# A change to a kernel

A Trainium2 kernel in raw Bass. Each change is traced through the code before it is run; then its result is given, and at the end why.

## The inputs

From the reference program:

~~~python
kernel_name = 'mk_flamingo_gated_d1_seqx_r4_b1c8b3'
~~~

The reference program's inputs, by name, type and shape:

~~~text
x: float32 [16, 128, 512]
ctx_512: float32 [16, 128, 128]
g_xattn: float32 [1]
g_ffn: float32 [1]
L0_ffn_w_gate: float32 [2048, 512]
L0_ffn_w_up: float32 [2048, 512]
L0_ffn_w_down: float32 [512, 2048]
~~~

## The kernel

This version passes the check below. Parts that the changes do not touch are left out, as marked.

~~~python
from contextlib import ExitStack
import concourse.bass as bass
from concourse import mybir
F32 = mybir.dt.float32
BF16 = mybir.dt.bfloat16
ALU = mybir.AluOpType
ACT = mybir.ActivationFunctionType
AX_X = mybir.AxisListType.X
P = 128
NB = 16
E = 512
NKV, G, D = 8, 4, 16
NH = NKV * G
HALF = NH // 2
ROWS = 2 * D
SLOT = 32
QUARTERS = 4
LEAD = 7
CHUNK = 4
I = 2048
NC = I // P
NJ = E // P
UB = 4
NU = NB // UB
UT = UB * P
T8 = P // NC
NG = UT // T8
NCH = 12
GS = 3
CH = 2048
EPS = 1e-5
MAGIC = 12582912.0
C_E = float(E) ** -0.5
C_I = float(I) ** -0.5
QMAX = 127.0
class Index:
    def __init__(self, reg, const, stride=1):
        self.reg, self.const, self.stride = reg, const, stride
    def __add__(self, k):
        return Index(self.reg, self.const + k, self.stride)
    def times(self, m, add=0):
        if self.reg is None:
            return m * self.const + add
        return self.reg * (m * self.stride) + (m * self.const + add)
def reach(eng, sem, value):
    if not isinstance(value, int) or value > 0:
        eng.wait_ge(sem, value)
def reach_apart(eng, past, *pairs):
    values = [v if isinstance(v, int) else eng.to_reg(v) for _, v in pairs]
    eng.wait_ge(past, 1)
    for (sem, _), v in zip(pairs, values):
        reach(eng, sem, v)
def flamingo_block(nc, x, k_t, v, w, gates, ident, had, had16, g_mask, g_mask_t, t_mask, out):
    with ExitStack() as ctx:
        def sb(name, shape, dt):
            return ctx.enter_context(nc.sbuf_tensor(name, shape, dt))
        sems = {}
        def sem(name):
            if name not in sems:
                sems[name] = ctx.enter_context(nc.semaphore(name))
            return sems[name]
        ps = ctx.enter_context(nc.psum_tensor("ps", [P, 8, 512], F32))
        x_all = sb("x_all", [P, NB, E], F32)
        wst = sb("wst", [P, 25600], F32)
        reg = sb("reg", [P, 16384], F32)
# ... lines 66 to 69 left out
        def w_chunk(c):
            return wst[:, bass.ds(c * CH + 1024, CH)]
        def w_half(c, h):
            return wst[:, bass.ds(c * CH + (1024 + h * (CH // 2)), CH // 2)]
        def t_chunk(c):
            return tern[:, bass.ds(c * CH, CH)]
        at = [0]
        def carve(cols):
            at[0] += cols
            return reg[:, at[0] - cols:at[0]]
# ... lines 80 to 96 left out
        X = wst[:, 12288:20480].rearrange("p (g c t) -> p g c t", g=NG, c=NC)
        q1_t = wst[:, 20480:21504].bitcast(BF16).rearrange("p (j t) -> p j t", j=NJ)
        gs = [wst[:, 21504 + 512 * i:22016 + 512 * i] for i in range(GS)]
        q_int = wst[:, 23040:23552]
        xn, bf, xn_t = (wst[:, 23552 + 512 * i:24064 + 512 * i] for i in range(3))
        s_row = wst[:, 25088:25600]
        Y = reg[:, 0:8192].rearrange("p (g a) -> p g a", g=NG)
        Z = reg[:, 8192:16384].rearrange("p (g a) -> p g a", g=NG)
        q_z = reg[:, 0:4096].bitcast(BF16).rearrange("p (g a) -> p g a", g=NG)
        q2_t = reg[:, 8192:12288].bitcast(BF16).rearrange("p (c t) -> p c t", c=NC)
        q2_last = wst[:, 12288:16384].bitcast(BF16).rearrange("p (c t) -> p c t", c=NC)
        below = scratch4k[:, :].bitcast(BF16)
        ident_f = sb("ident_f", [P, P], F32)
        ident_b = sb("ident_b", [P, P], BF16)
        had_f = sb("had_f", [P, P], F32)
        had16_f = sb("had16_f", [P, P], F32)
        ones_f = sb("ones_f", [P, P], F32)
        gm = sb("gm", [P, NG + 3 * (P // T8)], F32)
        gmt = sb("gmt", [NG, UB, P], F32)
        t8m = sb("t8m", [P, T8], F32)
# ... lines 117 to 133 left out
        q_sc = diag[0:NG, :].rearrange("g (c t) -> g c t", c=NC)
        m8u = sb("m8u", [P, T8], F32)
        q_b = sb("q_b", [P, 512], BF16)
        su = sb("su", [NG, 2, T8], F32)
        mz = sb("mz", [P, NG], F32)
        cz = sb("cz", [NG, 6, T8], F32)
        z_sc = sb("z_sc", [P, NG], F32)
        f_sel = sb("f_sel", [P, UB, T8], F32)
        f_tok = sb("f_tok", [P, UB], F32)
        C_BANKS = 2
        M_BANK = ps[:, 7, 0:256].bitcast(BF16)
        FIRST_TURN, FIRST_HAD, SECOND_TURN = (2, 5, 8, 11), (4, 6, 9, 12), (6, 9, 12, 15)
        LAST_DVE, LAST_ACT, LAST_POOL = (0, 3, 5), (1, 7), (2, 4, 6)
        TURN_BANKS, LAST_BANKS = (4, 5), (4, 5, 0, 1)
        FRONTS = {13: (0,), 14: (1,), 15: (2, 3)}
        FIRST_BANKS = (1, 4)
        G_BANKS = (0, 2)
        U_BANKS = (1, 3, 6)
        T_BANK = ps[:, 7, :]
        O_BANK = ps[:, 6, :]
        block = ctx.enter_context(nc.Block())
        def attention(step, middle=None):
            for b in range(-4, 17):
                step(b, "sums" if 1 <= b <= 6 else "ternary" if 7 <= b <= 12 else None)
                if b == 6 and middle:
                    middle()
        def exists(n):
            return 0 <= n < NB
        @block.sync
        def _(sp):
            def load_keys(c):
                for kv in range(NKV):
                    i, a = kv % 4, kv // 4
                    sp.dma_start(kpad[c % 2][32 * i + D * a:32 * i + D * a + D, :, a, :],
                                 k_t.rearrange("(d k) (b t) -> k d b t", k=NKV, b=NB)[kv, :, CHUNK * c:CHUNK * c + CHUNK, :]
                                 ).then_inc(sem(f"k_in{c % 2}"), 16)
            def load_values(c):
                sp.dma_start(v_raw.rearrange("p (b n) -> p b n", b=CHUNK),
                             v[CHUNK * c:CHUNK * c + CHUNK].rearrange("b t n -> t b n")).then_inc(sem("v_in"), 16)
            def load_x(c):
                sp.dma_start(x_all[:, 4 * c:4 * c + 4, :],
                             x[4 * c:4 * c + 4].rearrange("b t e -> t b e")).then_inc(sem(f"x_in{c}"), 16)
            sp.dma_start(x_all[:, 0, :], x[0]).then_inc(sem("x_zero"), 16)
            sp.dma_start(ident_f[:, :], ident).then_inc(sem("ident_in"), 16)
            sp.wait_ge(sem("k_zero"), 1)
            load_keys(0)
            sp.dma_start(x_all[:, 1:4, :], x[1:4].rearrange("b t e -> t b e")).then_inc(sem("x_in0"), 16)
            load_values(0)
            for dst, src in ((graw, gates), (had_f, had), (had16_f, had16), (t8m, t_mask)):
                sp.dma_start(dst[:, :], src).then_inc(sem("const_in"), 16)
            sp.dma_start(gm[:, :], g_mask).then_inc(sem("const_in"), 16)
            sp.dma_start(gmt[:, :, :], g_mask_t).then_inc(sem("const_in"), 16)
            sp.wait_ge(sem("k_zero"), 2)
            load_keys(1)
            load_x(1)
            sp.wait_ge(sem("v_set"), 1)
            load_values(1)
            load_x(2)
            load_x(3)
            for c in (2, 3):
                sp.wait_ge(sem("cols_done"), QUARTERS * CHUNK * (c - 1))
                load_keys(c)
                sp.wait_ge(sem("v_set"), c)
                load_values(c)
            def store(u):
                for tb in range(UB):
                    reach_apart(sp, sem("x_zero"), (sem("out_done"), u.times(UB, tb + 1)))
                    sp.dma_start(out[u.times(UB, tb)], x_all[:, u.times(UB, tb), :]).then_inc(sem("stored"), 16)
            with sp.Fori(0, NU) as i:
                store(Index(i, 0))
            sp.wait_ge(sem("stored"), 16 * NB)
# ... lines 205 to 218 left out
            def rsqrt(n, ready, done, par):
                reach(pool, sem(ready), n.times(1, 1))
                pool.tensor_tensor(rstd[:, par:par + 1], ve[:, par:par + 1], mhalf[:, :],
                                   ALU.pow).then_inc(sem(done), 1)
            def rsqrt_q(n):
                if not exists(n):
                    return
                pool.wait_ge(sem("ve_done"), n + 1)
                pool.tensor_tensor(rstd[:, n % 2:n % 2 + 1], ve[:, n % 2:n % 2 + 1], mhalf[:, :],
                                   ALU.pow).then_inc(sem("rs_done"), 1)
            def place_values(c):
                pool.wait_ge(sem("v_in"), 16 * (c + 1))
                reach(pool, sem("pv_done"), 2 * CHUNK * (c - 1))
                pool.tensor_copy(v_pad[c % 2][:, :, :, 0:D].rearrange("p b k d -> p (b k) d"),
                                 v_raw.rearrange("p (m d) -> p m d", d=D)).then_inc(sem("v_set"), 1)
# ... lines 234 to 251 left out
            def add_attention(n, kvh):
                if not exists(n):
                    return
                pool.wait_ge(sem("fin_done"), 2 * n + kvh + 1)
                xv = x_all[:, n, :].rearrange("p (d h) -> p d h", d=D)[:, :, HALF * kvh:HALF * kvh + HALF]
                pool.tensor_tensor(xv, xv, att[kvh], ALU.add).then_inc(sem(f"x1_done{kvh}"), 1)
            def step(b, weights):
                split_max(b + 1)
                add_attention(b - 1, 0)
                add_attention(b - 1, 1)
                rsqrt_q(b + 4)
                if b in (-1, 0, 4, 8):
                    place_values((b + 4) // 4)
                for tb in FRONTS.get(b, ()):
                    rsqrt(Index(None, tb), "f_ve", "f_rs", 2)
            attention(step)
            def rsqrt4(u):
                for tb in range(UB):
                    rsqrt(Index(u.reg, UB * u.const + tb, UB) if u.reg is not None else Index(None, UB * u.const + tb),
                          "f_ve", "f_rs", 2)
            def scale(u, pieces=range(8)):
                reach(pool, sem("c_sc"), u.times(1, 1))
                for p in pieces:
                    z = Z[:, 8 * p:8 * p + 8, :]
                    sc = z_sc[:, 8 * p:8 * p + 8].unsqueeze(2).broadcast_to([P, 8, P])
                    pool.tensor_tensor(z, z, sc, ALU.mult).then_inc(sem("z_scaled"), 1)
# ... lines 278 to 282 left out
        def _(pe):
# ... lines 284 to 287 left out
            def strip(i):
                return slice(32 * i, 32 * i + ROWS)
# ... lines 290 to 329 left out
            def turn_out(n, kvh):
# ... lines 331 to 344 left out
                for g in range(G):
                    last = pe.transpose(T_BANK[:, P * g:P * g + P], o_t[kvh][:, P * g:P * g + P], ident_f[:, :])
                last.then_inc(sem("to_done"), 1)
            def turn_max(n):
                if not exists(n):
# ... lines 350 to 355 left out
                for g in range(G):
                    last = pe.transpose(M_BANK[:, P * g:P * g + P], m_parts[:, P * g:P * g + P], ident_b[:, :])
                last.then_inc(sem("tm_done"), 1)
            def turn_queries(n):
                if not exists(n):
# ... lines 361 to 366 left out
                for j in range(NJ):
                    last = pe.transpose(T_BANK[:, P * j:P * j + P], q_norm[n % 2][:, P * j:P * j + P], ident_f[:, :])
                last.then_inc(sem("tq_done"), 1)
            def step(b, weights):
                quarter(b, 0)
# ... lines 372 to 385 left out
            def middle():
                pe.wait_ge(sem("abs_done"), 2 * NCH)
                pe.wait_ge(sem("qt_done"), 10)
                pe.matmul(T_BANK[:, 0:2 * NCH], ones_f[:, :], part[:, :], start=True, stop=True).then_inc(sem("wsum_pe"), 1)
            def first_turn(n, xn=xn):
                reach(pe, sem("f_b2"), n.times(2, 2))
                reach(pe, sem("f_xt"), n.times(1))
                for j in range(NJ):
                    last = pe.transpose(ps[:, 0, P * j:P * j + P], xn[:, P * j:P * j + P], ident_f[:, :])
                last.then_inc(sem("f_t1"), 1)
            def first_had(n, bank=1):
                reach(pe, sem("f_xt"), n.times(1, 1))
                reach(pe, sem("f_qf"), n.times(1, 0 if bank == 1 and n.reg is not None else -1))
                for j in range(NJ):
                    last = pe.matmul(ps[:, bank, P * j:P * j + P], xn_t[:, P * j:P * j + P], had_f[:, :],
                                     start=True, stop=True)
                last.then_inc(sem("f_h"), 1)
            def second_turn(n, tb):
                reach(pe, sem("f_qb"), n.times(1, 1))
                reach(pe, sem("f_q1"), n.times(1))
                for j in range(NJ):
                    pe.transpose(ps[:, 2, 64 * j:64 * j + 64].bitcast(BF16), q_b[:, P * j:P * j + P], ident_b[:, :])
# ... lines 408 to 416 left out
            def batch(u, tb):
                return Index(u.reg, UB * u.const + tb, UB)
            def quantise_input(u, step):
                for tb in range(UB):
                    if step == FIRST_TURN[tb]:
                        first_turn(batch(u, tb))
                    if step == FIRST_HAD[tb]:
                        first_had(batch(u, tb))
                    if step == SECOND_TURN[tb]:
                        second_turn(batch(u, tb), tb)
            def gate_up(u, chain=None):
                reach(pe, sem("f_q1"), u.times(UB, UB))
                reach(pe, sem("f_sg"), u.times(UB, UB))
                reach(pe, sem("f_su"), u.times(1, 1))
                for ob in range(NC):
                    for m, name, banks, used in ((0, "g_done", G_BANKS, "gs_done"), (1, "u_done", U_BANKS, "h_done")):
                        n = len(banks)
                        if ob >= n:
                            pe.wait_ge(sem(used), u.times(NC, ob + 1 - n))
                        elif chain is not None and banks[ob] > 5:
                            pe.wait_ge(sem("z_out"), chain.times(16, 16))
                        for j in range(NJ):
                            last = pe.matmul(ps[:, banks[ob % n], :], tern_gu[:, m, j, P * ob:P * ob + P],
                                             q1_t[:, j, :], start=(j == 0), stop=(j == NJ - 1))
                        last.then_inc(sem(name), 1)
                    if chain is not None and ob >= 12:
                        turn(chain, ob - 12)
                    if chain is not None and ob == 2:
                        reach_apart(pe, sem("ones_set"),
                                    (sem("mz_done"), chain.times(4, 4)),
                                    (sem("y_out"), chain.times(16, 16)))
                        pe.transpose(ps[0:NG, 4, 0:P], mz[:, :], ident_f[:, :]).then_inc(sem("c_t1"), 1)
                    if chain is not None and ob == 5:
                        chain_back(chain)
            def chain_back(u):
                reach_apart(pe, sem("ones_set"), (sem("c_qs"), u.times(2, 2)))
                pe.transpose(ps[:, 5, 0:NG], diag[0:NG, :], ident_f[0:NG, 0:NG])
                for tb in range(UB):
                    last = pe.matmul(ps[:, 5, NG + T8 * tb:NG + T8 * tb + T8], gmt[:, tb, :], cz[:, 4, :],
                                     start=True, stop=True)
                last.then_inc(sem("c_t2"), 1)
            def transform(u, nxt):
                reach(pe, sem("h_done"), u.times(NC, NC))
                for s in range(17):
                    if s < 16:
                        if s > 1:
                            pe.wait_ge(sem("y_out"), u.times(16, s - 1))
                        for k in range(4):
                            last = pe.matmul(ps[:, 4 + s % 2, P * k:P * k + P],
                                             X[:, 4 * s + k, :, :].rearrange("p c t -> p (c t)"), had_f[:, :],
                                             start=True, stop=True)
                        last.then_inc(sem("a2_done"), 1)
                    if s > 0:
                        reach(pe, sem("y_out"), u.times(16, s))
                        if s > 2:
                            pe.wait_ge(sem("z_out"), u.times(16, s - 2))
                        elif s == 1:
                            pe.wait_ge(sem("su_kept"), u.times(1, 1))
                        pe.matmul(ps[:, 6 + (s - 1) % 2, :], had16_f[:, :],
                                  Y[:, 4 * s - 4:4 * s, :].rearrange("p g a -> p (g a)"),
                                  start=True, stop=True).then_inc(sem("b2_done"), 1)
                    if nxt is not None:
                        quantise_input(nxt, s)
            def turn(u, p, banks=TURN_BANKS):
                if p == 0:
                    reach(pe, sem("c_rd"), u.times(1, 1))
                reach(pe, sem("rounded"), u.times(8, p + 1))
                if p >= len(banks):
                    pe.wait_ge(sem("q2_done"), u.times(8, p + 1 - len(banks)))
                for k in range(8):
                    last = pe.transpose(ps[:, banks[p % len(banks)], 64 * k:64 * k + 64].bitcast(BF16),
                                        q_z[:, 8 * p + k, :], ident_b[:, :])
                last.then_inc(sem("t3_done"), 1)
            def down(u, tb, q2_t):
                reach(pe, sem("q2_done"), u.times(8, 2 * tb + 2))
                if tb > 1:
                    pe.wait_ge(sem("out_done"), u.times(UB, tb - 1))
                for c in range(NC):
                    last = pe.matmul(ps[:, 6 + tb % 2, :], q2_t[:, c, P * tb:P * tb + P], tern_d[:, c, :],
                                     start=(c == 0), stop=(c == NC - 1))
                last.then_inc(sem("d_done"), 1)
            def project(u):
                turn(u, 4)
                reach(pe, sem("h_done"), u.times(NC, 2 * NC - 1))
                down(u, 0, q2_t)
                turn(u, 5)
                turn(u, 6)
                down(u, 1, q2_t)
                turn(u, 7)
                down(u, 2, q2_t)
                down(u, 3, q2_t)
            def project_last(u):
                for p in range(4):
                    turn(u, p, LAST_BANKS)
                for tb in range(UB):
                    down(u, tb, q2_last)
                    for p in (2 * tb + 4, 2 * tb + 5):
                        if p < 8:
                            turn(u, p, LAST_BANKS)
# ... lines 516 to 518 left out
                if tb + 1 < UB:
                    first_turn(Index(None, tb + 1), xn_first[tb + 1])
                second_turn(Index(None, tb - 1), tb - 1)
            second_turn(Index(None, UB - 1), UB - 1)
            pe.wait_ge(sem("oev_done"), 2 * NB)
            pe.wait_ge(sem("fin_done"), 2 * NB)
            pe.wait_ge(sem("tern_done"), NCH)
            pe.wait_ge(sem("odd_done"), 2 * NCH)
            gate_up(Index(None, 0))
            with pe.Fori(0, NU - 1) as i:
                transform(Index(i, 0), Index(i, 1))
                gate_up(Index(i, 1), Index(i, 0))
                project(Index(i, 0))
            last_u = Index(None, NU - 1)
            transform(last_u, None)
            pe.wait_ge(sem("mz_done"), last_u.times(4, 5))
            pe.transpose(ps[0:NG, 4, 0:P], mz[:, :], ident_f[:, :]).then_inc(sem("c_t1"), 1)
            chain_back(last_u)
            project_last(last_u)
        @block.scalar
        def _(act):
            act.wait_ge(sem("ident_in"), 16)
            act.copy(ident_b[:, :], ident_f[:, :]).then_inc(sem("identb_set"), 1)
            def exp(n, j):
                if not exists(n):
                    return
                c = QUARTERS * n + j
                act.wait_ge(sem("cols_done"), c + 1)
                reach(act, sem("pv_done"), 2 * n + j // 2 - 1)
                bank = C_BANKS + 2 * (j % 2)
                act.activation(probs[:, 2 * j:2 * j + 2, :], ps[:, bank:bank + 2, :], ACT.Exp,
                               scale=D ** -0.5).then_inc(sem("exp_done"), 1)
            def copy_out(n, kvh):
                if not exists(n):
                    return
                act.wait_ge(sem("pv_done"), 2 * n + kvh + 1)
                reach(act, sem("to_done"), 2 * n + kvh - 1)
                act.copy(o_t[kvh], O_BANK).then_inc(sem("oev_done"), 1)
            def copy_max(n):
                if not exists(n):
                    return
                act.wait_ge(sem("tm_done"), n + 1)
                reach(act, sem("cols_done"), QUARTERS * (n - 1))
                act.copy(m_t[n % 2], M_BANK).then_inc(sem("mt_done"), 1)
            def copy_queries(n):
                if not exists(n):
                    return
                act.wait_ge(sem("tq_done"), n + 1)
                reach(act, sem("cols_done"), QUARTERS * (n - 2))
                act.copy(q_t[n % 3], T_BANK).then_inc(sem("qt_done"), 1)
            PLACES = (1, 2, 3, 3)
            def pieces(b, weights, place):
                for k, at in enumerate(PLACES):
                    if weights and at == place:
                        piece(b, weights, k)
# ... lines 574 to 618 left out
            def feed_first(n):
                reach(act, sem("f_t1"), n.times(1, 1))
                reach(act, sem("f_h"), n.times(1))
                act.copy(xn_t, ps[:, 0, :]).then_inc(sem("f_xt"), 1)
            def feed_second(n, tb):
                reach(act, sem("f_t2"), n.times(1, 1))
                act.copy(q1_t[:, :, P * tb:P * tb + P],
                         ps[:, 2, 0:256].bitcast(BF16).rearrange("p (j t) -> p j t", j=NJ)).then_inc(sem("f_q1"), 1)
                act.copy(s_row[:, P * tb:P * tb + P], ps[:, 3, 0:P]).then_inc(sem("f_sg"), 1)
            act.wait_ge(sem("mhalf_set"), 2)
            attention(step)
            def silu(u, ob):
                reach(act, sem("gs_done"), u.times(NC, ob + 1))
                g = gs[ob % GS]
                act.activation(g, g, ACT.Silu).then_inc(sem("silu_done"), 1)
            def batch(u, tb):
                return Index(u.reg, UB * u.const + tb, UB)
            def input_pieces(u, s):
                for tb in range(UB):
                    if s == FIRST_TURN[tb]:
                        feed_first(batch(u, tb))
                    if s == SECOND_TURN[tb]:
                        feed_second(batch(u, tb), tb)
            def evacuate(u, nxt):
                for s in range(18):
                    if s < 16:
                        reach(act, sem("a2_done"), u.times(16, s + 1))
                        act.copy(Y[:, 4 * s:4 * s + 4, :].rearrange("p g a -> p (g a)"),
                                 ps[:, 4 + s % 2, :]).then_inc(sem("y_out"), 1)
                    if 0 < s < 17:
                        reach(act, sem("b2_done"), u.times(16, s))
                        act.copy(Z[:, 4 * s - 4:4 * s, :].rearrange("p g a -> p (g a)"),
                                 ps[:, 6 + (s - 1) % 2, :]).then_inc(sem("z_out"), 1)
                    if nxt is not None:
                        input_pieces(nxt, s)
            def turned(u, p, q2_t, banks=TURN_BANKS):
                if p == 0 and u.reg is not None:
                    reach(act, sem("rounded"), u.times(8, 4))
                reach(act, sem("t3_done"), u.times(8, p + 1))
                act.copy(q2_t[:, :, 64 * p:64 * p + 64].rearrange("p c (g t) -> p g c t", g=8),
                         ps[:, banks[p % len(banks)], :].bitcast(BF16).rearrange("p (g c t) -> p g c t", g=8, c=NC)
                         ).then_inc(sem("q2_done"), 1)
            for tb in range(UB):
                if 0 < tb < UB - 1:
                    feed_first(Index(None, tb + 1))
                feed_second(Index(None, tb), tb)
            for ob in range(NC):
                silu(Index(None, 0), ob)
            with act.Fori(0, NU - 1) as i:
                evacuate(Index(i, 0), Index(i, 1))
                for ob in range(NC):
                    silu(Index(i, 1), ob)
                    if ob >= 12:
                        turned(Index(i, 0), ob - 12, q2_t)
                for p in range(4, 8):
                    turned(Index(i, 0), p, q2_t)
                act.wait_ge(sem("d_done"), Index(i, 0).times(UB, UB))
            last_u = Index(None, NU - 1)
            evacuate(last_u, None)
            act.wait_ge(sem("c_sc"), NU)
            for p, then in zip(LAST_ACT, ((0, 1), (2, 3, 4, 5, 6, 7))):
                for g in range(8 * p, 8 * p + 8):
                    last = act.activation(Z[:, g, :], Z[:, g, :], ACT.Copy, scale=z_sc[:, g:g + 1])
                last.then_inc(sem("last_act"), 1)
                for q in then:
                    turned(last_u, q, q2_last, LAST_BANKS)
        @block.vector
        def _(dve):
# ... lines 687 to 697 left out
            def statistics(n, names, par):
                dve.bn_stats(st[:, :], x_all[:, n.times(1), :]).then_inc(sem(names[0]), 1)
                reach_apart(dve, sem("tanh_done"), (sem(names[0]), n.times(1, 1)))
                dve.bn_aggr(mv[:, par, :], st[:, :]).then_inc(sem(names[1]), 1)
                dve.wait_ge(sem(names[1]), n.times(1, 1))
                dve.tensor_scalar(ve[:, par:par + 1], mv[:, par, 1:2], EPS, None, ALU.add).then_inc(sem(names[2]), 1)
            def normalise(n, dst, rs, done, par):
                dve.wait_ge(sem(rs), n.times(1, 1))
                dve.tensor_scalar(dst, x_all[:, n.times(1), :], mv[:, par, 0:1], rstd[:, par:par + 1],
                                  ALU.subtract, ALU.mult).then_inc(sem(done), 1)
            def statistics_q(n):
                if not exists(n):
# ... lines 710 to 714 left out
                par = n % 2
                dve.bn_stats(st[:, :], x_all[:, n, :]).then_inc(sem("bn_done"), 1)
                dve.wait_ge(sem("bn_done"), n + 1)
                dve.bn_aggr(mv[:, par, :], st[:, :]).then_inc(sem("mv_done"), 1)
                dve.wait_ge(sem("mv_done"), n + 1)
                dve.tensor_scalar(ve[:, par:par + 1], mv[:, par, 1:2], EPS, None, ALU.add).then_inc(sem("ve_done"), 1)
            def normalise_q(n):
                if not exists(n):
                    return
                par = n % 2
                dve.wait_ge(sem("rs_done"), n + 1)
                reach(dve, sem("tq_done"), n - 1)
                dve.tensor_scalar(q_norm[par].rearrange("p (m a d) -> p m a d", a=2, d=D),
                                  x_all[:, n, :].rearrange("p (d a m) -> p m a d", d=D, a=2),
                                  mv[:, par, 0:1], rstd[:, par:par + 1], ALU.subtract, ALU.mult).then_inc(sem("qn_done"), 1)
            def maximum(n, k):
                if not exists(n):
# ... lines 732 to 739 left out
            def finish(n, kvh):
# ... lines 741 to 747 left out
                dve.scalar_tensor_tensor(att[kvh], t[:, 0:D, :], tg[:, 0:1], r_sum[:, kvh, :].unsqueeze(1).broadcast_to([P, D, HALF]),
                                         ALU.mult, ALU.mult).then_inc(sem("fin_done"), 1)
            def step(b, weights):
                maximum(b + 1, 3)
# ... lines 752 to 770 left out
            def middle():
                dve.wait_ge(sem("wsum_pe"), 1)
                dve.tensor_reduce(wsum[:, :], T_BANK[:, 0:2 * NCH].rearrange("p (m c) -> p m c", m=3),
                                  AX_X, ALU.add).then_inc(sem("wsum_done"), 1)
                dve.wait_ge(sem("wsum_done"), 1)
                dve.tensor_scalar(wsc[:, :], wsum[:, :], 1.0 / (E * I), EPS, ALU.mult, ALU.max).then_inc(sem("wsc_done"), 1)
                dve.wait_ge(sem("wsc_done"), 1)
                dve.tensor_scalar(th[:, 0, :], wsc[:, :], 0.5, None, ALU.mult).then_inc(sem("th_done"), 1)
                dve.tensor_scalar(th[:, 1, :], wsc[:, :], -0.5, None, ALU.mult).then_inc(sem("th_done"), 1)
                dve.tensor_scalar(wsd_tg[:, :], wsc[:, 2:3], tg[:, 1:2], 1.0 / QMAX, ALU.mult, ALU.mult
                                  ).then_inc(sem("th_done"), 1)
# ... lines 782 to 784 left out
            def lower(t):
                n = 2 * t
                dve.tensor_scalar(below, w_chunk(n), th[:, 1, n // 4:n // 4 + 1], None, ALU.is_lt
                                  ).then_inc(sem("tern_done"), 1)
            def upper(t):
                n = 2 * t
                dve.wait_ge(sem("tern_done"), 2 * t + 1)
                reach(dve, sem("odd_done"), 4 * (t // 2))
                dve.scalar_tensor_tensor(t_chunk(n), w_chunk(n), th[:, 0, n // 4:n // 4 + 1], below, ALU.is_gt,
                                         ALU.subtract).then_inc(sem("tern_done"), 1)
            def batch(u, tb):
                return Index(u.reg, UB * u.const + tb, UB)
            def front(n, xn=xn):
                statistics(n, ("f_bn", "f_mv", "f_ve"), 2)
                if n.reg is not None:
                    dve.wait_ge(sem("f_t1"), n.times(1))
                normalise(n, xn, "f_rs", "f_ap", 2)
                dve.wait_ge(sem("f_ap"), n.times(1, 1))
                h = E // 2
                dve.tensor_tensor(bf[:, 0:h], xn[:, 0:h], xn[:, h:E], ALU.add).then_inc(sem("f_b1"), 1)
                dve.tensor_tensor(bf[:, h:E], xn[:, 0:h], xn[:, h:E], ALU.subtract).then_inc(sem("f_b1"), 1)
                dve.wait_ge(sem("f_b1"), n.times(2, 2))
                b4 = bf.rearrange("p (a b c) -> p a b c", a=2, b=2)
                x4 = xn.rearrange("p (a b c) -> p a b c", a=2, b=2)
                dve.tensor_tensor(x4[:, :, 0, :], b4[:, :, 0, :], b4[:, :, 1, :], ALU.add).then_inc(sem("f_b2"), 1)
                dve.tensor_tensor(x4[:, :, 1, :], b4[:, :, 0, :], b4[:, :, 1, :], ALU.subtract).then_inc(sem("f_b2"), 1)
            def back(n, tb, u, bank=1):
                reach(dve, sem("f_h"), n.times(1, 1))
                dve.tensor_reduce(f_max[:, 0:1], ps[:, bank, :], AX_X, ALU.max, apply_absolute_value=True
                                  ).then_inc(sem("f_c"), 1)
                dve.wait_ge(sem("f_c"), n.times(5, 1))
                dve.tensor_scalar(f_max[:, 1:2], f_max[:, 0:1], C_E, EPS, ALU.mult, ALU.max).then_inc(sem("f_c"), 1)
                dve.wait_ge(sem("f_c"), n.times(5, 2))
                dve.reciprocal(f_max[:, 2:3], f_max[:, 1:2]).then_inc(sem("f_c"), 1)
                dve.tensor_scalar(f_max[:, 4:6], wsc[:, 0:2], f_max[:, 1:2], 1.0 / QMAX, ALU.mult, ALU.mult
                                  ).then_inc(sem("f_c"), 1)
                dve.wait_ge(sem("f_c"), n.times(5, 4))
                dve.tensor_scalar(f_max[:, 3:4], f_max[:, 2:3], QMAX * C_E, None, ALU.mult).then_inc(sem("f_c"), 1)
                dve.wait_ge(sem("f_c"), n.times(5, 5))
                dve.tensor_scalar(q_int, ps[:, bank, :], f_max[:, 3:4], MAGIC, ALU.mult, ALU.add
                                  ).then_inc(sem("f_qf"), 1)
                dve.wait_ge(sem("f_qf"), n.times(1, 1))
                reach(dve, sem("f_t2"), n.times(1))
                dve.tensor_scalar(q_b[:, :], q_int, MAGIC, None, ALU.subtract).then_inc(sem("f_qb"), 1)
                dve.tensor_scalar(diag[:, :], ident_f[:, :], f_max[:, 4:5], None, ALU.mult).then_inc(sem("f_dg"), 1)
                dve.tensor_scalar(m8u[:, :], t8m[:, :], f_max[:, 5:6], None, ALU.mult).then_inc(sem("f_dg"), 1)
                if tb == UB - 1:
                    reach(dve, sem("f_t2"), n.times(1, 1))
                    reach(dve, sem("f_sg"), n.times(1, 1))
                    dve.tensor_reduce(su[:, 0, :], ps[0:NG, 3, P:P + UB * T8].rearrange("g (b t) -> g t b", b=UB),
                                      AX_X, ALU.add).then_inc(sem("f_su"), 1)
            def inputs(u, peaks_of):
                front(batch(u, 0))
                for tb in range(UB):
                    if tb + 1 < UB:
                        front(batch(u, tb + 1))
                    back(batch(u, tb), tb, u)
                    if tb > 0:
                        peak(peaks_of, tb - 1)
            def gate(u, ob):
                reach(dve, sem("g_done"), u.times(NC, ob + 1))
                reach(dve, sem("h_done"), u.times(NC, ob + 1 - GS))
                dve.tensor_tensor(gs[ob % GS], ps[:, G_BANKS[ob % 2], :], s_row, ALU.mult).then_inc(sem("gs_done"), 1)
            def hidden(u, ob):
                reach(dve, sem("silu_done"), u.times(NC, ob + 1))
                reach(dve, sem("u_done"), u.times(NC, ob + 1))
                dve.tensor_tensor(X[:, :, ob, :], ps[:, U_BANKS[ob % 3], :].rearrange("p (g t) -> p g t", g=NG),
                                  gs[ob % GS].rearrange("p (g t) -> p g t", g=NG), ALU.mult).then_inc(sem("h_done"), 1)
            def keep_scales(u):
                dve.wait_ge(sem("f_su"), u.times(1, 1))
                dve.tensor_copy(su[:, 1, :], su[:, 0, :]).then_inc(sem("su_kept"), 1)
                dve.wait_ge(sem("su_kept"), u.times(1, 1))
            def peak(u, q):
                peak_of(u, 16 * q, 16 * q + 16)
            def peak_of(u, g0, g1):
                reach(dve, sem("z_out"), u.times(16, g1 // 4))
                dve.tensor_reduce(mz[:, g0:g1], Z[:, g0:g1, :], AX_X, ALU.max,
                                  apply_absolute_value=True).then_inc(sem("mz_done"), 1)
            def chain(u):
                c = sem("c_step")
                dve.wait_ge(sem("c_t1"), u.times(1, 1))
                dve.tensor_reduce(cz[:, 0, :], ps[0:NG, 4, 0:P].rearrange("g (c t) -> g t c", c=NC), AX_X, ALU.max
                                  ).then_inc(c, 1)
                dve.wait_ge(c, u.times(5, 1))
                dve.tensor_tensor(cz[:, 1, :], cz[:, 0, :], su[:, 1, :], ALU.mult).then_inc(c, 1)
                dve.wait_ge(c, u.times(5, 2))
                dve.tensor_scalar(cz[:, 2, :], cz[:, 1, :], C_I, EPS, ALU.mult, ALU.max).then_inc(c, 1)
                dve.wait_ge(c, u.times(5, 3))
                dve.reciprocal(cz[:, 3, :], cz[:, 2, :]).then_inc(c, 1)
                dve.tensor_scalar(cz[:, 4, :], cz[:, 2, :], wsd_tg[0:NG, :], None, ALU.mult).then_inc(sem("c_qs"), 1)
                dve.wait_ge(c, u.times(5, 4))
                dve.tensor_tensor(cz[:, 5, :], cz[:, 3, :], su[:, 1, :], ALU.mult).then_inc(c, 1)
                dve.wait_ge(c, u.times(5, 5))
                dve.tensor_scalar(q_sc[:, :, :], cz[:, 5, :].unsqueeze(1).broadcast_to([NG, NC, T8]), QMAX * C_I, None,
                                  ALU.mult).then_inc(sem("c_qs"), 1)
            def chain_end(u):
                dve.wait_ge(sem("c_t2"), u.times(1, 1))
                dve.tensor_copy(z_sc[:, :], ps[:, 5, 0:NG]).then_inc(sem("c_sc"), 1)
                dve.tensor_tensor(f_sel[:, :, :], ps[:, 5, NG:NG + UB * T8].rearrange("p (b t) -> p b t", b=UB),
                                  t8m[:, :].unsqueeze(1).broadcast_to([P, UB, T8]), ALU.mult).then_inc(sem("c_rd"), 1)
                dve.wait_ge(sem("c_rd"), u.times(1, 1))
                dve.tensor_reduce(f_tok[:, :], f_sel[:, :, :], AX_X, ALU.add).then_inc(sem("c_f"), 1)
            def rounding(u, p):
                if p == 0:
                    dve.wait_ge(sem("b2_done"), u.times(16, 16))
                dve.wait_ge(sem("z_scaled"), u.times(8, p + 1))
                dve.tensor_scalar(q_z[:, 8 * p:8 * p + 8, :], Z[:, 8 * p:8 * p + 8, :], MAGIC, MAGIC,
                                  ALU.add, ALU.subtract).then_inc(sem("rounded"), 1)
            def outputs(u):
                dve.wait_ge(sem("c_f"), u.times(1, 1))
                for tb in range(UB):
                    dve.wait_ge(sem("d_done"), u.times(UB, tb + 1))
                    xv = x_all[:, u.times(UB, tb), :]
                    dve.scalar_tensor_tensor(xv, ps[:, 6 + tb % 2, :], f_tok[:, tb:tb + 1], xv, ALU.mult, ALU.add
                                             ).then_inc(sem("out_done"), 1)
            attention(step, middle)
            for tb in range(1, UB):
                back(Index(None, tb), tb, Index(None, 0), FIRST_BANKS[tb % 2])
            dve.wait_ge(sem("x1_done0"), NB)
            dve.wait_ge(sem("x1_done1"), NB)
            def gates_and_chain(u, prev):
                reach(dve, sem("a2_done"), u.times(16))
                for ob in range(NC):
                    gate(u, ob)
                    if ob > 0:
                        hidden(u, ob - 1)
                    if prev is not None:
                        if ob == 0:
                            peak(prev, 3)
                        if ob == 3:
                            chain(prev)
                        if ob == 6:
                            chain_end(prev)
                        if ob >= 9:
                            rounding(prev, ob - 9)
                hidden(u, NC - 1)
                if prev is not None:
                    rounding(prev, 7)
            gates_and_chain(Index(None, 0), None)
            with dve.Fori(0, NU - 1) as i:
                keep_scales(Index(i, 0))
                inputs(Index(i, 1), Index(i, 0))
                gates_and_chain(Index(i, 1), Index(i, 0))
                outputs(Index(i, 0))
            u = Index(None, NU - 1)
            keep_scales(u)
            for q in range(3):
                peak(u, q)
            peak_of(u, 48, 60)
            peak_of(u, 60, 64)
            chain(u)
            chain_end(u)
            dve.wait_ge(sem("c_sc"), NU)
            for p in range(8):
                z = Z[:, 8 * p:8 * p + 8, :]
                if p in LAST_DVE:
                    dve.tensor_tensor(z, z, z_sc[:, 8 * p:8 * p + 8].unsqueeze(2).broadcast_to([P, 8, P]),
                                      ALU.mult).then_inc(sem("last_dve"), 1)
                    dve.wait_ge(sem("last_dve"), LAST_DVE.index(p) + 1)
                elif p in LAST_ACT:
                    dve.wait_ge(sem("last_act"), LAST_ACT.index(p) + 1)
                else:
                    dve.wait_ge(sem("z_scaled"), u.times(8, LAST_POOL.index(p) + 1))
                if p == 0:
                    dve.wait_ge(sem("b2_done"), u.times(16, 16))
                dve.tensor_scalar(q_z[:, 8 * p:8 * p + 8, :], z, MAGIC, MAGIC,
                                  ALU.add, ALU.subtract).then_inc(sem("rounded"), 1)
            outputs(u)
def _features(a):
    s = a.shape[:-1]
    n = len(s)
    a = a.reshape(s + (2, 4, G, D))
    return a.transpose(tuple(range(n)) + (n + 3, n, n + 2, n + 1)).reshape(s + (E,))
def _features_back(a):
    s = a.shape[:-1]
    n = len(s)
    a = a.reshape(s + (D, 2, G, 4))
    return a.transpose(tuple(range(n)) + (n + 1, n + 3, n + 2, n)).reshape(s + (E,))
def _hadamard(np, n):
    h = np.ones((1, 1), np.float32)
    while h.shape[0] < n:
        h = np.block([[h, h], [h, -h]])
    return h
def kernel(**inputs):
# ... lines 969 to 994 left out
    args = [nc.dram_tensor(n, a.shape, mybir.dt.from_np(a.dtype), kind="ExternalInput").ap()
            for n, a in arrays.items()]
    out = nc.dram_tensor("out", (NB, P, E), F32, kind="ExternalOutput").ap()
# ... lines 998 to 1001 left out
~~~

## The check

Each version is built for the chip and then run in the instruction-level simulator with its race detector on. The run must end, and the outputs must be finite and agree with the reference within bounds. A version can fail by a data race, a semaphore race, a deadlock, NaN or inf, wrong values, a read of memory that it has not written, or a refusal by the build. The simulator fills memory that was never written with NaN and refuses most reads of bytes that still belong to an earlier tile.

## Change 1, to the kernel above

~~~diff
--- before.py
+++ after.py
@@ -104,6 +104,7 @@
         Z = reg[:, 8192:16384].rearrange("p (g a) -> p g a", g=NG)
         q_z = reg[:, 0:4096].bitcast(BF16).rearrange("p (g a) -> p g a", g=NG)
         q2_t = reg[:, 8192:12288].bitcast(BF16).rearrange("p (c t) -> p c t", c=NC)
+        q2_kept = reg[:, 4096:8192].bitcast(BF16).rearrange("p (c t) -> p c t", c=NC)
         q2_last = wst[:, 12288:16384].bitcast(BF16).rearrange("p (c t) -> p c t", c=NC)
         below = scratch4k[:, :].bitcast(BF16)
         ident_f = sb("ident_f", [P, P], F32)
@@ -140,11 +141,15 @@
         z_sc = sb("z_sc", [P, NG], F32)
         f_sel = sb("f_sel", [P, UB, T8], F32)
         f_tok = sb("f_tok", [P, UB], F32)
+        f_tok_last = sb("f_tok_last", [P, UB], F32)
         C_BANKS = 2
         M_BANK = ps[:, 7, 0:256].bitcast(BF16)
         FIRST_TURN, FIRST_HAD, SECOND_TURN = (2, 5, 8, 11), (4, 6, 9, 12), (6, 9, 12, 15)
         LAST_DVE, LAST_ACT, LAST_POOL = (0, 3, 5), (1, 7), (2, 4, 6)
         TURN_BANKS, LAST_BANKS = (4, 5), (4, 5, 0, 1)
+        RING = 8
+        KEPT_OUT = {0: 1, 2: 2, 5: 3}
+        KEPT_BANKS = {4: 3, 5: 0, 6: 2, 7: 1}
         FRONTS = {13: (0,), 14: (1,), 15: (2, 3)}
         FIRST_BANKS = (1, 4)
         G_BANKS = (0, 2)
@@ -395,7 +400,7 @@
                 last.then_inc(sem("f_t1"), 1)
             def first_had(n, bank=1):
                 reach(pe, sem("f_xt"), n.times(1, 1))
-                reach(pe, sem("f_qf"), n.times(1, 0 if bank == 1 and n.reg is not None else -1))
+                reach(pe, sem("f_qf"), n.times(1, 0 if bank == 1 and (n.reg is not None or n.const >= UB) else -1))
                 for j in range(NJ):
                     last = pe.matmul(ps[:, bank, P * j:P * j + P], xn_t[:, P * j:P * j + P], had_f[:, :],
                                      start=True, stop=True)
@@ -455,12 +460,14 @@
                     last = pe.matmul(ps[:, 5, NG + T8 * tb:NG + T8 * tb + T8], gmt[:, tb, :], cz[:, 4, :],
                                      start=True, stop=True)
                 last.then_inc(sem("c_t2"), 1)
-            def transform(u, nxt):
+            def transform(u, nxt, ring=16):
                 reach(pe, sem("h_done"), u.times(NC, NC))
                 for s in range(17):
                     if s < 16:
                         if s > 1:
                             pe.wait_ge(sem("y_out"), u.times(16, s - 1))
+                        elif nxt is None:
+                            pe.wait_ge(sem("q2_done"), 8 * (NU - 2) + 3 + s)
                         for k in range(4):
                             last = pe.matmul(ps[:, 4 + s % 2, P * k:P * k + P],
                                              X[:, 4 * s + k, :, :].rearrange("p c t -> p (c t)"), had_f[:, :],
@@ -473,10 +480,12 @@
                         elif s == 1:
                             pe.wait_ge(sem("su_kept"), u.times(1, 1))
                         pe.matmul(ps[:, 6 + (s - 1) % 2, :], had16_f[:, :],
-                                  Y[:, 4 * s - 4:4 * s, :].rearrange("p g a -> p (g a)"),
+                                  Y[:, 4 * ((s - 1) % ring):4 * ((s - 1) % ring) + 4, :].rearrange("p g a -> p (g a)"),
                                   start=True, stop=True).then_inc(sem("b2_done"), 1)
                     if nxt is not None:
                         quantise_input(nxt, s)
+                    elif s in (1, 2):
+                        turn_kept(s + 5)
             def turn(u, p, banks=TURN_BANKS):
                 if p == 0:
                     reach(pe, sem("c_rd"), u.times(1, 1))
@@ -487,9 +496,19 @@
                     last = pe.transpose(ps[:, banks[p % len(banks)], 64 * k:64 * k + 64].bitcast(BF16),
                                         q_z[:, 8 * p + k, :], ident_b[:, :])
                 last.then_inc(sem("t3_done"), 1)
+            def turn_kept(p):
+                pe.wait_ge(sem("rounded"), 8 * (NU - 2) + p + 1)
+                for k in range(8):
+                    last = pe.transpose(ps[:, KEPT_BANKS[p], 64 * k:64 * k + 64].bitcast(BF16),
+                                        q_z[:, 8 * p + k, :], ident_b[:, :])
+                last.then_inc(sem("t3_done"), 1)
             def down(u, tb, q2_t):
                 reach(pe, sem("q2_done"), u.times(8, 2 * tb + 2))
                 if tb > 1:
+                    pe.wait_ge(sem("out_done"), u.times(UB, tb - 1))
+                elif q2_t is q2_kept:
+                    pe.wait_ge(sem("z_out"), 16 * NU - 1 + tb)
+                elif q2_t is q2_last:
                     pe.wait_ge(sem("out_done"), u.times(UB, tb - 1))
                 for c in range(NC):
                     last = pe.matmul(ps[:, 6 + tb % 2, :], q2_t[:, c, P * tb:P * tb + P], tern_d[:, c, :],
@@ -525,15 +544,26 @@
             pe.wait_ge(sem("tern_done"), NCH)
             pe.wait_ge(sem("odd_done"), 2 * NCH)
             gate_up(Index(None, 0))
-            with pe.Fori(0, NU - 1) as i:
+            with pe.Fori(0, NU - 2) as i:
                 transform(Index(i, 0), Index(i, 1))
                 gate_up(Index(i, 1), Index(i, 0))
                 project(Index(i, 0))
-            last_u = Index(None, NU - 1)
-            transform(last_u, None)
+            kept_u, last_u = Index(None, NU - 2), Index(None, NU - 1)
+            transform(kept_u, last_u)
+            gate_up(last_u, kept_u)
+            pe.wait_ge(sem("h_done"), last_u.times(NC, 14))
+            turn_kept(4)
+            pe.wait_ge(sem("gs_done"), last_u.times(NC, 15))
+            turn_kept(5)
+            transform(last_u, None, RING)
+            down(kept_u, 0, q2_kept)
             pe.wait_ge(sem("mz_done"), last_u.times(4, 5))
+            pe.wait_ge(sem("y_out"), last_u.times(16, 16))
             pe.transpose(ps[0:NG, 4, 0:P], mz[:, :], ident_f[:, :]).then_inc(sem("c_t1"), 1)
+            down(kept_u, 1, q2_kept)
             chain_back(last_u)
+            down(kept_u, 2, q2_kept)
+            down(kept_u, 3, q2_kept)
             project_last(last_u)
         @block.scalar
         def _(act):
@@ -639,11 +669,13 @@
                         feed_first(batch(u, tb))
                     if s == SECOND_TURN[tb]:
                         feed_second(batch(u, tb), tb)
-            def evacuate(u, nxt):
+            def evacuate(u, nxt, ring=16):
                 for s in range(18):
                     if s < 16:
                         reach(act, sem("a2_done"), u.times(16, s + 1))
-                        act.copy(Y[:, 4 * s:4 * s + 4, :].rearrange("p g a -> p (g a)"),
+                        if s >= ring:
+                            act.wait_ge(sem("b2_done"), u.times(16, s - ring + 1))
+                        act.copy(Y[:, 4 * (s % ring):4 * (s % ring) + 4, :].rearrange("p g a -> p (g a)"),
                                  ps[:, 4 + s % 2, :]).then_inc(sem("y_out"), 1)
                     if 0 < s < 17:
                         reach(act, sem("b2_done"), u.times(16, s))
@@ -651,6 +683,8 @@
                                  ps[:, 6 + (s - 1) % 2, :]).then_inc(sem("z_out"), 1)
                     if nxt is not None:
                         input_pieces(nxt, s)
+                    elif s in (2, 3):
+                        turned_kept(s + 4)
             def turned(u, p, q2_t, banks=TURN_BANKS):
                 if p == 0 and u.reg is not None:
                     reach(act, sem("rounded"), u.times(8, 4))
@@ -658,13 +692,18 @@
                 act.copy(q2_t[:, :, 64 * p:64 * p + 64].rearrange("p c (g t) -> p g c t", g=8),
                          ps[:, banks[p % len(banks)], :].bitcast(BF16).rearrange("p (g c t) -> p g c t", g=8, c=NC)
                          ).then_inc(sem("q2_done"), 1)
+            def turned_kept(p):
+                act.wait_ge(sem("t3_done"), 8 * (NU - 2) + p + 1)
+                act.copy(q2_kept[:, :, 64 * p:64 * p + 64].rearrange("p c (g t) -> p g c t", g=8),
+                         ps[:, KEPT_BANKS[p], :].bitcast(BF16).rearrange("p (g c t) -> p g c t", g=8, c=NC)
+                         ).then_inc(sem("q2_done"), 1)
             for tb in range(UB):
                 if 0 < tb < UB - 1:
                     feed_first(Index(None, tb + 1))
                 feed_second(Index(None, tb), tb)
             for ob in range(NC):
                 silu(Index(None, 0), ob)
-            with act.Fori(0, NU - 1) as i:
+            with act.Fori(0, NU - 2) as i:
                 evacuate(Index(i, 0), Index(i, 1))
                 for ob in range(NC):
                     silu(Index(i, 1), ob)
@@ -673,8 +712,17 @@
                 for p in range(4, 8):
                     turned(Index(i, 0), p, q2_t)
                 act.wait_ge(sem("d_done"), Index(i, 0).times(UB, UB))
-            last_u = Index(None, NU - 1)
-            evacuate(last_u, None)
+            kept_u, last_u = Index(None, NU - 2), Index(None, NU - 1)
+            evacuate(kept_u, last_u)
+            for ob in range(NC):
+                silu(last_u, ob)
+                if ob == 12:
+                    act.wait_ge(sem("rounded"), kept_u.times(8, 4))
+                if ob >= 12:
+                    turned(kept_u, ob - 12, q2_kept)
+            turned_kept(4)
+            turned_kept(5)
+            evacuate(last_u, None, RING)
             act.wait_ge(sem("c_sc"), NU)
             for p, then in zip(LAST_ACT, ((0, 1), (2, 3, 4, 5, 6, 7))):
                 for g in range(8 * p, 8 * p + 8):
@@ -796,7 +844,7 @@
                 return Index(u.reg, UB * u.const + tb, UB)
             def front(n, xn=xn):
                 statistics(n, ("f_bn", "f_mv", "f_ve"), 2)
-                if n.reg is not None:
+                if n.reg is not None or n.const >= UB:
                     dve.wait_ge(sem("f_t1"), n.times(1))
                 normalise(n, xn, "f_rs", "f_ap", 2)
                 dve.wait_ge(sem("f_ap"), n.times(1, 1))
@@ -877,7 +925,7 @@
                 dve.wait_ge(c, u.times(5, 5))
                 dve.tensor_scalar(q_sc[:, :, :], cz[:, 5, :].unsqueeze(1).broadcast_to([NG, NC, T8]), QMAX * C_I, None,
                                   ALU.mult).then_inc(sem("c_qs"), 1)
-            def chain_end(u):
+            def chain_end(u, f_tok=f_tok):
                 dve.wait_ge(sem("c_t2"), u.times(1, 1))
                 dve.tensor_copy(z_sc[:, :], ps[:, 5, 0:NG]).then_inc(sem("c_sc"), 1)
                 dve.tensor_tensor(f_sel[:, :, :], ps[:, 5, NG:NG + UB * T8].rearrange("p (b t) -> p b t", b=UB),
@@ -890,13 +938,15 @@
                 dve.wait_ge(sem("z_scaled"), u.times(8, p + 1))
                 dve.tensor_scalar(q_z[:, 8 * p:8 * p + 8, :], Z[:, 8 * p:8 * p + 8, :], MAGIC, MAGIC,
                                   ALU.add, ALU.subtract).then_inc(sem("rounded"), 1)
-            def outputs(u):
+            def output(u, tb, f_tok=f_tok):
+                dve.wait_ge(sem("d_done"), u.times(UB, tb + 1))
+                xv = x_all[:, u.times(UB, tb), :]
+                dve.scalar_tensor_tensor(xv, ps[:, 6 + tb % 2, :], f_tok[:, tb:tb + 1], xv, ALU.mult, ALU.add
+                                         ).then_inc(sem("out_done"), 1)
+            def outputs(u, f_tok=f_tok):
                 dve.wait_ge(sem("c_f"), u.times(1, 1))
                 for tb in range(UB):
-                    dve.wait_ge(sem("d_done"), u.times(UB, tb + 1))
-                    xv = x_all[:, u.times(UB, tb), :]
-                    dve.scalar_tensor_tensor(xv, ps[:, 6 + tb % 2, :], f_tok[:, tb:tb + 1], xv, ALU.mult, ALU.add
-                                             ).then_inc(sem("out_done"), 1)
+                    output(u, tb, f_tok)
             attention(step, middle)
             for tb in range(1, UB):
                 back(Index(None, tb), tb, Index(None, 0), FIRST_BANKS[tb % 2])
@@ -921,19 +971,24 @@
                 if prev is not None:
                     rounding(prev, 7)
             gates_and_chain(Index(None, 0), None)
-            with dve.Fori(0, NU - 1) as i:
+            with dve.Fori(0, NU - 2) as i:
                 keep_scales(Index(i, 0))
                 inputs(Index(i, 1), Index(i, 0))
                 gates_and_chain(Index(i, 1), Index(i, 0))
                 outputs(Index(i, 0))
-            u = Index(None, NU - 1)
+            kept_u, u = Index(None, NU - 2), Index(None, NU - 1)
+            keep_scales(kept_u)
+            inputs(u, kept_u)
+            gates_and_chain(u, kept_u)
             keep_scales(u)
             for q in range(3):
                 peak(u, q)
             peak_of(u, 48, 60)
             peak_of(u, 60, 64)
             chain(u)
-            chain_end(u)
+            dve.wait_ge(sem("c_f"), NU - 1)
+            output(kept_u, 0)
+            chain_end(u, f_tok_last)
             dve.wait_ge(sem("c_sc"), NU)
             for p in range(8):
                 z = Z[:, 8 * p:8 * p + 8, :]
@@ -949,7 +1004,9 @@
                     dve.wait_ge(sem("b2_done"), u.times(16, 16))
                 dve.tensor_scalar(q_z[:, 8 * p:8 * p + 8, :], z, MAGIC, MAGIC,
                                   ALU.add, ALU.subtract).then_inc(sem("rounded"), 1)
-            outputs(u)
+                if p in KEPT_OUT:
+                    output(kept_u, KEPT_OUT[p])
+            outputs(u, f_tok_last)
 def _features(a):
     s = a.shape[:-1]
     n = len(s)
~~~

### Trace

1. The hunks in order.
 - New view `q2_kept = reg[:, 4096:8192]`, inside Y (0:8192).
 - New `f_tok_last`, and `RING`, `KEPT_OUT`, `KEPT_BANKS`.
 - `first_had` and `front`: the waits on `f_qf` and `f_t1` also hold for a constant n >= 4.
 - PE `transform`: ring argument, a `q2_done` wait for s = 0, 1, and `turn_kept(6)`, `turn_kept(7)` at s = 1, 2.
 - `turn_kept`, and new branches in `down`.
 - PE main: the loop is cut to NU-2 = 2 trips and unit 2 is peeled; its down is moved into unit 3.
 - ACT: `evacuate` ring, `turned_kept`, peeled unit.
 - DVE: `chain_end`, `output`, `outputs` take f_tok; peeled unit; kept outputs put into the tail.

2. Addresses in reg. q_z is 0:4096, q2_kept is 4096:8192, Z is 8192:16384. A Y column group s takes 4 groups of 128, so 512 columns. With ring 8, Y uses 0:4096, exactly q_z. Does the last unit's Y overwrite q_z of unit 2 while pieces remain unturned? q_z piece p is 8 groups × 128 bf16 = 512 fp32 columns, the same as Y slot p. `evacuate(last_u, None, 8)` writes slot s after `a2_done` >= 48+s+1. For s = 0..5, pieces 0..5 were transposed earlier on PE. ACT ran `turned_kept(4)`, `turned_kept(5)` first, which waited on `t3_done` >= 22, so pieces 0..5 have been read. Slot 6: `turn_kept(6)` is at s=1 on PE; ACT's `turned_kept(6)` is at s=2, before the s=6 copy. Slot 7: `turned_kept(7)` at s=3 precedes s=7. Closed by `act.wait_ge(sem("t3_done"), 8 * (NU - 2) + p + 1)`.

3. Does q2_kept overwrite unit 2's Y that is still being read? Y groups 32..63 of unit 2 are read by the B2 matmuls of `transform(kept_u, last_u)`. `turned(kept_u, 0, ...)` needs `t3_done` >= 17, whose turn waited on `c_rd` >= 3 and `rounded` >= 17; DVE's `rounding` p=0 waited `b2_done` >= 48. All B2 are done. This also guards q_z writes over Y 0:4096.

4. Does `turned` for kept_u at p = 0 skip a wait, since `u.reg is not None` fails? The explicit `act.wait_ge(sem("rounded"), kept_u.times(8, 4))` at ob == 12 restores it. It protected Z against q2_t; q2_kept is not in Z. Does `rounded` >= 20 deadlock with ACT at ob=12? Silu ob 12 has been issued. DVE reaches rounding p=3 at ob=12, after gate(12) and hidden(11), which needs silu 11. No cycle.

5. Z of unit 2 against Z writes of unit 3. ACT writes Z slot s-1 after `b2_done` >= 48+s and the `q2` waits. Z slot 0 is first written at s=1 of `evacuate(last_u)`, after `turned_kept(5)`. Z of unit 2 is read by `rounding(prev, 0..7)`; piece p covers Z slots 2p and 2p+1. Slot 14 (piece 7) is written at s=15, after `turned_kept(7)` at s=3, hence `rounded` >= 24. Slot 0..3 at s=1..4: pieces 0 and 1 are rounded. Slots 4 to 11 belong to pieces 2..5, rounded before `turned_kept(5)` (`rounded` >= 22). Closed. Pool scaling wrote Z earlier than rounding, through `z_scaled`.

6. PSUM banks of `turn_kept`. Bank 3 (piece 4) is a U bank. U_BANKS = (1, 3, 6): ob%3 = 1 uses bank 3, with last use ob = 13. Hidden(13) is `h_done` 48+14; the wait `last_u.times(NC, 14)` = 62 covers it. Bank 0 (piece 5): G bank for even ob, last ob=14, read by gate(14), `gs_done` 63: `times(NC, 15)` = 63. Piece 6 bank 2: G for odd ob, last 15, gate(15). `transform(last_u)` begins with `h_done` >= 64, so gate 15 is done. Piece 7 bank 1: ob=15, hidden(15), `h_done` 64. All clear.
 The PE at gate_up's end issued u_done for ob=15, and rounding 4..6 lie at DVE ob 13..15 and 7 at the end. `turn_kept(4)` waits `rounded` 21 at DVE ob=13; no cycle.

7. Banks 4 and 5 in the last transform. Turns p=0..3 use TURN_BANKS 4, 5, 4, 5 in `gate_up` at ob 12..15. A2 s=0 writes bank 4 and must follow ACT's copy of piece 2: `q2_done` >= 8·2+3+0 = 19. s=1: 20 for piece 3. Correct. The old path's `turn` for p >= 2 waits `q2_done` itself.
 Before, PE's `y_out` wait covered s>1 only; the same holds.
 Unit 3's transform B2 banks 6, 7: bank 6 was U bank ob=0,3,..,15, `h_done` 64 clears it. Bank 7: last used by unit 2's B2; z_out for unit 2 is complete by `banks[ob] > 5` at ob=2. Closed.

8. Ring on PE: the B2 read at s uses slot (s-1)%8 after `y_out` >= 48+s. ACT overwrites slot at s >= 8 after `b2_done` >= 48 + s - 8 + 1: B2 number s-8 done. At s=8 that is B2 index 0, count 49. PE issues it at s=1. ACT at s=8 awaits A2 9 and b2 49; both come earlier. No cycle. `y_out` on PE for A2 s=9 waits y 8: fine.
 X is wst 12288:20480; q2_last is 12288:16384 and is written only by ACT's `turned` copies for `last_u`, after `c_rd` 4.

9. New order in PE tail: `down(kept_u, 0, q2_kept)` waits `q2_done` >= 18, then `z_out` >= 16·4-1+0 = 63. Bank 6 holds B2 indices 0,2,..,14; index 14's copy is z_out 48+15 = 63. For tb=1, 64 covers bank 7. Closed. ACT reaches q2_done 24 by s=3, so this cannot stall. Are q2_kept columns touched by Y of unit 3? With the ring Y ends at 4096. Closed.

10. `pe.wait_ge(sem("mz_done"), last_u.times(4, 5))` = 17. Unit 2's four peaks: three in `inputs(u, kept_u)` and one at ob==0, total 12; then 3 + 2 = 17. Then c_t1 writes bank 4: `y_out` >= 64 covers A2 index 14. Then DVE `chain(u)` reads it. PE then does `down(kept_u, 1)` into bank 7 on `z_out` 64, then `chain_back` which waits `c_qs` >= 8. chain_back writes bank 5; A2 index 15 was copied at y_out 64.
 DVE: chain(u), then `c_f` >= 3, `output(kept_u, 0)` waiting `d_done` >= 9, issued before c_t1. Then `chain_end` waits `c_t2` 4. PE gets there without `out_done`: down 0 and 1 use only z_out. No cycle.

11. `down(kept_u, 2)` waits `out_done` >= 8+1 = 9: DVE's output(kept, 0). `down(kept_u, 3)` waits 10: output(kept, 1), placed after DVE p=0 rounding. It waits `d_done` 10, from down 1. PE is held in down 3 until then. DVE p=0 is LAST_DVE, so `rounded` 25 depends on no PE step except b2_done. Then DVE p=1 waits `last_act` 1: ACT does its scaling of piece 1 after `c_sc` 4. Fine. DVE p=2 waits `z_scaled` >= 24+1; output(kept, 2) waits d_done 11; p=5: output(kept, 3) waits d_done 12, from down 3, which needs q2_done 24 and out_done 10. No cycle.
 PE then `project_last`: turn p=0 waits `c_rd` 4, `rounded` 25. Banks (4,5,0,1): bank 4 was read by chain, bank 5 by chain_end: c_rd covers. Bank 0 held piece 5 and bank 1 piece 7; ACT's copies gave q2_done 24, already awaited by `down(kept_u, 3)`.
 Is q_z for unit 3 written over Y still read? `b2_done` >= 64 at p=0 covers it.

12. `down(last_u, 0)` waits `out_done` >= u.times(4, -1) = 11, and tb=1 waits 12, so output(kept, 2) and (kept, 3) have read banks 6 and 7. PE waits for out 12 only after turns 0..5 are issued; DVE output(kept,3) follows DVE p=5 rounding, whose own inputs are last_dve only. For p=4 DVE waits Pool z_scaled 26; no PE dependence. Tb=0: q2_done 26 from ACT. ACT order: pieces 1, then q 0, 1, then piece 7 scaled, then q 2... `turned(last_u, 1)` needs `t3_done` 26, with rounded 26 from DVE p=1, which has last_act 1. DVE then p=2, whose output(kept, 2) needs d_done 11; PE issued it before. Fine.

13. Does q2_last (X) conflict? ACT writes after t3_done 25: A2 all done. f_tok for kept is read in `output(kept_u, ...)`, while `chain_end(u, f_tok_last)` writes another tensor. DVE reads f_tok after `c_f` >= 3; f_tok_last after `c_f` >= 4 in `outputs(u, ...)`. `c_f` is incremented once per chain_end.

14. Peeled constants. In `front(n)` the const >= UB gives `f_t1` >= n for n=12..15. PE `first_turn(batch(last_u, tb))` uses const Index; `first_had` bank=1 waits `f_qf` >= n; in the loop version the same numbers. Steps through `first_turn`, `feed_first`, `back` and `peak` take n.times only, so integers replace registers. The remainder of `second_turn` is left out and its dependence on n cannot be judged.

15. Removed waits: ACT's `d_done` wait at the loop end falls away for unit 2. It kept Z writes off q2_t while `down` read it. Unit 2's data now sits in q2_kept, and nothing after `turned_kept(7)` writes 4096:8192. Unit 1's copy of that wait (`d_done` >= 8) is in trip i = 1 and still precedes unit 2's `evacuate`.
 Formerly `su_kept` also came after DVE's `outputs` of the previous unit, so banks 6 and 7 were free at B2. For unit 3 no down of unit 2 has yet run, and bank 6 was freed by hidden(15), as found in step 7.

16. PSUM collisions on one bank between engines. `turned_kept(6)` on ACT reads bank 2 while PE writes 4 to 7 or bank 1. DVE's `output(kept_u, 0)` reads bank 6 while PE works in banks 7 and 5; `down(kept_u, 2)` waits for it. The Trainium skill's PSUM page calls for guarding by bank and quadrant, and each reuse above has such a semaphore. Each `down` accumulation stays in one bank, 6 or 7, and starts with `start=(c == 0)`.

17. Legality. q2_kept is an SBUF bf16 destination for ACT and a PE operand, f_tok_last a [P, 4] fp32 operand as f_tok is. Its 16 bytes of data per partition are small growth. Every q2_kept column is written by pieces 0..7 before the downs that read them (`q2_done` 18, 20, 22, 24).

18. Forecast: no fault was found. The riskiest new access is unit 3's ring copies into reg 0:4096, over q_z pieces 6 and 7 still to be turned; ACT's `t3_done` waits in `turned_kept(s + 4)` at s = 2 and 3 close it before slots 6 and 7 are written. The reuse of ring slots is closed by `act.wait_ge(sem("b2_done"), u.times(16, s - ring + 1))`. The residual doubt lies in the left-out Pool loop and `second_turn`. The version should pass.

Verdict before the run: it passes the check (chance of passing: 85 in 100).

### Result

The version passed the check. It also gave the right result on a Trainium2 chip.

## Why change 1 passed

A near version failed with a data race:

~~~text
PsumBankConflict: PSUM bank conflict (core 0): PE WRITE(ps) and the earlier Activation READ(ps) both use PSUM bank 4, partitions 0-31, and nothing orders them: the earlier instruction is Activation instruction #419 and engine PE is only synchronized with Activation instructions through #418.
Prior Instruction I-4424 : ACT TensorCopy wait:S[t3_done]>=21 out=[dt.bfloat16@reg_set+8448:[[32768, 128], [8, 8], [512, 16], [1, 8]]] in=[dt.bfloat16@ps_set+4096:[[8192, 128], [1, 1024]]]  update:S[q2_done]++1
[cut]
~~~

From that version to this one:

~~~diff
--- before.py
+++ after.py
@@ -150,5 +150,5 @@
         RING = 8
         KEPT_OUT = {0: 1, 2: 2, 5: 3}
-        KEPT_BANKS = {6: 0, 7: 1}
+        KEPT_BANKS = {4: 3, 5: 0, 6: 2, 7: 1}
         FRONTS = {13: (0,), 14: (1,), 15: (2, 3)}
         FIRST_BANKS = (1, 4)
@@ -467,4 +467,6 @@
                         if s > 1:
                             pe.wait_ge(sem("y_out"), u.times(16, s - 1))
+                        elif nxt is None:
+                            pe.wait_ge(sem("q2_done"), 8 * (NU - 2) + 3 + s)
                         for k in range(4):
                             last = pe.matmul(ps[:, 4 + s % 2, P * k:P * k + P],
@@ -550,6 +552,8 @@
             transform(kept_u, last_u)
             gate_up(last_u, kept_u)
-            turn(kept_u, 4)
-            turn(kept_u, 5)
+            pe.wait_ge(sem("h_done"), last_u.times(NC, 14))
+            turn_kept(4)
+            pe.wait_ge(sem("gs_done"), last_u.times(NC, 15))
+            turn_kept(5)
             transform(last_u, None, RING)
             down(kept_u, 0, q2_kept)
@@ -717,6 +721,6 @@
                 if ob >= 12:
                     turned(kept_u, ob - 12, q2_kept)
-            turned(kept_u, 4, q2_kept)
-            turned(kept_u, 5, q2_kept)
+            turned_kept(4)
+            turned_kept(5)
             evacuate(last_u, None, RING)
             act.wait_ge(sem("c_sc"), NU)
~~~

The change peels unit 2 out of the loop, so its pieces are still leaving PSUM when unit 3's `transform` starts. Before the change, `project` ended with `down(u, 3, q2_t)`, whose `q2_done` wait for all eight pieces freed banks 4 and 5 for the next transform's first two writes, which carry no `y_out` wait.

The near version issued `turn(kept_u, 4)` and `turn(kept_u, 5)` into `TURN_BANKS` 4 and 5, then wrote bank 4 at s = 0. The reader in the message waits `t3_done` >= 21 = 16 + 4 + 1 and writes bf16 column 8448 = 8192 + 64·4: it is ACT's copy of piece 4. PE's last wait on ACT, in turn 5, was `q2_done` >= 20, piece 3's copy, likely the #418 of the message. Nothing ordered piece 4's read before the matmul.

The passing version sends pieces 4 and 5 to banks 3 and 0 after `h_done` 62 and `gs_done` 63. `pe.wait_ge(sem("q2_done"), 8 * (NU - 2) + 3 + s)` gives 19 and 20, so pieces 2 and 3 have left banks 4 and 5. The deciding rule is in the message and the Trainium skill's PSUM page: accesses by two engines to one bank and quadrant must be ordered.

The trace in hindsight. The forecast was right. Step 7 decided it, with 19 for bank 4 and 20 for bank 5; step 6 cleared banks 3, 0, 2 and 1.

Step 7 is false in "bank 6 was U bank ob=0,3,..,15": `U_BANKS[2]` serves ob = 2, 5, 8, 11, 14. Step 15 repeats it in "bank 6 was freed by hidden(15)": it is hidden(14), `h_done` 63, still covered by the wait for 64.

Step 11 is false in "depends on no PE step except b2_done": DVE first passes `chain_end`, which waits `c_t2` >= 4 from `chain_back` on PE; that call precedes `down(kept_u, 2, q2_kept)`, so no cycle follows.

The doubt over the left-out Pool loop and `second_turn` in steps 14 and 18 is settled by the passing run and the right result on the chip.

To carry over. When a peeled iteration defers its last matmuls, list the semaphore waits those matmuls carried, and check that each PSUM bank the next unit writes first has a wait reaching the count of its last reader's copy.
